# A change to a kernel

A Trainium2 kernel in raw Bass. Each change is traced through the code before it is run; then its result is given, and at the end why.

## The inputs

From the reference program:

~~~python
kernel_name = 'mk_prb_d2_jaxref_r8_b1c2cc'
~~~

The reference program's inputs, by name, type and shape:

~~~text
L0_attn_x: float32 [8, 256, 256]
L0_attn_W: float32 [256, 256]
L0_attn_lam_logit: float32 [4]
L0_attn_eta: float32 [4]
L0_attn_gamma: float32 [256]
L0_attn_beta: float32 [256]
L0_ffn_Wg: float32 [8, 256, 256]
L0_ffn_Wu: float32 [8, 256, 256]
L0_ffn_Wd: float32 [8, 256, 256]
L0_ffn_Ga: float32 [2, 256, 64]
L0_ffn_Gb: float32 [2, 64, 256]
L0_ffn_Ua: float32 [2, 256, 64]
L0_ffn_Ub: float32 [2, 64, 256]
L0_ffn_Da: float32 [2, 256, 64]
L0_ffn_Db: float32 [2, 64, 256]
L0_ffn_Wr: float32 [256, 8]
L0_ffn_temperature: float32 [1]
L1_attn_Wr: float32 [256, 256]
L1_attn_Wk: float32 [256, 256]
L1_attn_Wv: float32 [256, 256]
L1_attn_Wo: float32 [256, 256]
L1_attn_decay: float32 [256]
L1_attn_gn_weight: float32 [256]
L1_attn_gn_bias: float32 [256]
L1_ffn_gate_w: float32 [8, 256]
L1_ffn_expert_w: float32 [8, 256, 256]
L1_ffn_expert_b: float32 [8, 256]
~~~

## The kernel

This version passes the check below. Parts that the changes do not touch are left out, as marked.

~~~python
import math
from contextlib import ExitStack
import numpy as np
import concourse.bass as bass
from concourse import mybir
from concourse.alu_op_type import AluOpType as ALU
F32 = mybir.dt.float32
F32R = mybir.dt.float32r
I32 = mybir.dt.int32
U32 = mybir.dt.uint32
ACT = mybir.ActivationFunctionType
AX = mybir.AxisListType
P = 128
BATCH, TIME, D = 8, 256, 256
E = 8
RANK = 64
LORA = 6
KC = D // P
GB = 2
GT = GB * TIME
TILES = GT // P
GROUPS = BATCH // GB
SCAN_STEP = 5
SCANS = 4
# ... lines 25 to 34 left out
NAMES = [f"gate{ORDER[0]}", f"up{ORDER[0]}"]
for _s in range(1, E):
    NAMES += [f"gate{ORDER[_s]}", f"up{ORDER[_s]}", f"down{ORDER[_s - 1]}"]
    if _s == SCAN_STEP:
        NAMES += ["mix"]
NAMES += [f"down{ORDER[E - 1]}", "r", "k", "v"] + [f"expert{_e}" for _e in range(E)] + ["o"]
WHERE = {name: n for n, name in enumerate(NAMES)}
MATS = len(NAMES)
WHOLE = slice(0, TILES)
# ... lines 44 to 54 stand in the diff
    def __call__(self, instruction):
# ... lines 56 to 63 stand in the diff
            return ctx.enter_context(nc.sbuf_tensor(name, shape, dt))
        def sem(name):
            return ctx.enter_context(nc.semaphore(name))
        w_hi = sb("w_hi", [P, MATS, KC, D], F32R)
        w_lo_at = nc.sbuf_base
        w_lo = sb("w_lo", [P, MATS, KC, D], F32R)
        w_raw = nc.alloc_sbuf_tensor_at("w_raw", [P, MATS, KC * D], F32, offset=w_lo_at)
        routers = sb("routers", [P, 2, KC, 2, E], F32R)
        toep_hi = sb("toep_hi", [P, TIME], F32R)
        toep_lo = sb("toep_lo", [P, TIME], F32R)
# ... lines 74 to 84 stand in the diff
        bias_raw = sb("bias_raw", [P, D])
        mean_w = bias_raw[:, 0:P]
        xres = sb("xres", [P, TILES, D])
        ln = sb("ln", [P, TILES, D])
        xT_hi = sb("xT_hi", [P, KC, GT], F32R)
        xT_lo = sb("xT_lo", [P, KC, GT], F32R)
        y_at = nc.sbuf_base
        sb("y_area", [P, 2, KC, GT])
        yT_hi = nc.alloc_sbuf_tensor_at("yT_hi", [P, KC, GT], F32R, offset=y_at)
# ... lines 94 to 100 stand in the diff
        mid_at = nc.sbuf_base
        mid = sb("mid", [P, KC, GT])
        mid_hi = sb("mid_hi", [P, 2, KC, GT], F32R)
        mid_lo = sb("mid_lo", [P, 2, KC, GT], F32R)
        acc = sb("acc", [P, TILES, D])
        att_hi, att_lo = mid_hi[:, 1, :, :], mid_lo[:, 1, :, :]
        att = ln[:, :, :].rearrange("p (c b) t -> p c b t", c=KC)
        gates_wide = mid[:, 1, 0:TILES * BIAS_K].rearrange("p (t c) -> p t c", t=TILES)
        gatesT = nc.alloc_sbuf_tensor_at("gatesT", [BIAS_K, GT], F32R, offset=mid_at)
        stats0 = sb("stats0", [P, TILES, 6])
        mv0 = sb("mv0", [P, TILES, 2])
        rstd0 = sb("rstd0", [P, TILES])
# ... lines 113 to 115 left out
        shift_h = sb("shift_h", [P, TILES])
# ... lines 117 to 128 left out
        th0 = sb("th0", [P, TILES, E])
        dist = sb("dist", [P, TILES, E])
# ... lines 131 to 137 stand in the diff
        top_f = sb("top_f", [P, TILES, 2])
        picked = sb("picked", [P, TILES, 2, E])
        sums = sb("sums", [P, TILES])
        none_in = sb("none_in", [P, TILES])
        weight0 = sb("weight0", [P, TILES, E])
        logit1 = sb("logit1", [P, TILES, E])
# ... lines 144 to 150 stand in the diff
            for n in ("G0", "U0", "G1", "U1", "D0", "D1", "M0", "M1")]
        GU = [G0, U0, G1, U1]
        DN = [D0, D1]
        MT = [M0, M1]
        LORA_PS = [D0, D1, M0, M1, M0, M1]
        LORA_FACTORS = [(gu_factors, 0), (gu_factors, 0), (gu_factors, RANK), (gu_factors, RANK),
                        (down_factors, 0), (down_factors, 0)]
# ... lines 158 to 165 stand in the diff
        bias_made = sem("bias_made")
        routers_ready = sem("routers_ready")
        routed = sem("routed")
        x_loaded = [sem(f"x_loaded{h}") for h in range(2)]
        stored = sem("stored")
        const_made = sem("const_made")
        lam_tanh = sem("lam_tanh")
        decay_tanh = sem("decay_tanh")
        toep_made = sem("toep_made")
# ... lines 175 to 182 left out
        logit0_ps = sem("logit0_ps")
        logit0_ready = sem("logit0_ready")
        chain_back = sem("chain_back")
        xn_ready = sem("xn_ready")
# ... lines 187 to 194 left out
        scan_stats_ready = sem("scan_stats_ready")
# ... lines 196 to 202 left out
        mid_ready = sem("mid_ready")
        mid_hi_ready = sem("mid_hi_ready")
        mid_lo_ready = sem("mid_lo_ready")
# ... lines 206 to 215 left out
        gates_ready = sem("gates_ready")
# ... lines 217 to 223 left out
        gain_ready = sem("gain_ready")
# ... lines 225 to 231 left out
        def at(g, per, n):
            return g * per + n
        def w_at(tile, name, k, cols=slice(0, D)):
            return tile[:, WHERE[name], k, cols]
        def load_x(eng, g, half):
            rows = x[bass.ds(g * GT + half * 2 * P, 2 * P), :]
            eng.dma_start(xres[:, 2 * half:2 * half + 2, :], rows.rearrange("(t p) d -> p t d", p=P))\
# ... lines 239 to 243 left out
        def _(sp):
            def load_chunk(c):
                first, end = CHUNKS[c]
                sp.dma_start(w_raw[:, first:end, :], weights[:, first:end, :]).then_inc(chunk_loaded[c], 16)
            def load_gu(e):
                rows = slice(e * RANK, (e + 1) * RANK)
                sp.dma_start(gu_factors[rows, :, :], lora_gu[rows, :, :]).then_inc(lora_gu_loaded[e], 16)
# ... lines 251 to 263 stand in the diff
            for c in range(7, len(CHUNKS)):
                load_chunk(c)
            sp.wait_ge(toep_made, 1)
            sp.dma_start(gamma[:, :], gamma_row[:, :].partition_broadcast(P)).then_inc(gamma_loaded, 16)
            def group(g):
                for t in range(TILES):
                    sp.wait_ge(result_ready, at(g, TILES, t + 1) + TILES)
                    sp.dma_start(out[bass.ds(g * GT + t * P, P), :], ln[:, t, :]).then_inc(stored, 16)
            for g in range(GROUPS):
                group(g)
            sp.wait_ge(stored, 16 * TILES * (GROUPS + 1))
        @block.gpsimd
        def _(pool):
# ... lines 277 to 279 left out
            nc.gpsimd.memset(carry_gain[:, 0, :], 0.0).then_inc(const_made, 1)
# ... lines 281 to 284 left out
            nc.gpsimd.affine_select(out=carry_gain[:, 0, :], in_=carry_gain[:, 0, :],
                                    compare_op=ALU.not_equal, fill=1.0, base=0, pattern=[[-1, TIME]],
# ... lines 287 to 292 stand in the diff
            def split_low(first, end):
                for n in range(first, end):
                    pool.wait_ge(high_ready, n + 1)
                    flat = w_lo[:, n, :, :].rearrange("p k d -> p (k d)")
# ... lines 297 to 308 stand in the diff
            row = BIAS_ROWS[1]
            nc.gpsimd.tensor_tensor(bias_w[row:row + E, :], bias_raw[row:row + E, :],
# ... lines 311 to 319 stand in the diff
                    pool.wait_ge(scan_normed, at(g, TILES, t + 1))
                    nc.gpsimd.tensor_tensor(scan_part[:, t, :], scan_part[:, t, :], gamma[:, :], ALU.mult)\
                        .then_inc(scan_scaled, 1)
                pool.wait_ge(down_added, at(g, 2 * E, 2 * SCAN_STEP + 2))
# ... lines 324 to 327 left out
            def att_low(g):
                for c in range(KC):
                    pool.wait_ge(att_hi_ready, at(g, KC, c + 1))
# ... lines 331 to 341 stand in the diff
            def need(name):
                n = WHERE[name] + 1
                if n <= FIRST:
                    pe.wait_ge(first_ready, n)
                else:
                    pe.wait_ge(rest_ready, n - FIRST)
            def passes(out_ap, pairs, first=True, last=True):
                n = 0
                for a_hi, a_lo, b_hi, b_lo in pairs:
                    for a, b in ((a_hi, b_hi), (a_hi, b_lo), (a_lo, b_hi)):
                        ins = nc.tensor.matmul(out_ap, a, b, start=(first and n == 0),
# ... lines 353 to 355 left out
            def lora(i):
                src, row = LORA_FACTORS[i]
                a, b = src[row:row + RANK, 2 * (i % 2), :], src[row:row + RANK, 2 * (i % 2) + 1, :]
                for k in range(KC):
                    ins = nc.tensor.matmul(LORA_PS[i][:, k * D:(k + 1) * D], a[:, k * P:(k + 1) * P], b,
                                           start=True, stop=True)
                ins.then_inc(lora_ps, 1)
            def transpose_x(g):
                for k in range(KC):
# ... lines 365 to 370 stand in the diff
            def router(bank, layer, hi, lo, done):
                for t in range(TILES):
                    cols = slice(t * P, (t + 1) * P)
                    for n, (part, k) in enumerate([(part, k) for part in (hi, lo) for k in range(KC)]):
                        ins = nc.tensor.matmul(bank[:, t * 2 * E:(t + 1) * 2 * E], part[:, k, cols],
                                               routers[:, layer, k, :, :].rearrange("p a e -> p (a e)"),
                                               start=n == 0, stop=n == 2 * KC - 1)
                ins.then_inc(done, 1)
            def scan_input(g):
                need("mix")
                for b in range(GB):
                    for half in range(2):
                        cols = slice((2 * b + half) * P, (2 * b + half + 1) * P)
                        ins = passes(MT[b][:, half * D:(half + 1) * D],
                                     [(xT_hi[:, k, cols], xT_lo[:, k, cols], w_at(w_hi, "mix", k),
                                       w_at(w_lo, "mix", k)) for k in range(KC)])
                    ins.then_inc(z_ps, 1)
            def scan(g):
# ... lines 389 to 391 left out
                passes(M0[:, :], [(*now, yT_hi[:, 0, :], yT_lo[:, 0, :])]).then_inc(h_ps, 1)
                passes(M1[:, :], [(*before, yT_hi[:, 0, :], yT_lo[:, 0, :]),
                                  (*now, yT_hi[:, 1, :], yT_lo[:, 1, :])]).then_inc(h_ps, 1)
            def first_gate_up():
                for up in range(2):
                    n = WHERE[NAMES[up]]
                    cols = slice(0, P)
                    for k in range(KC):
                        pe.wait_ge(high_ready, n + 1)
                        pe.wait_ge(xT_hi_ready, k + 1)
                        nc.tensor.matmul(GU[up][:, :], w_hi[:, n, k, cols], xT_hi[:, k, :], start=k == 0, stop=False)
                    for k in range(KC):
                        pe.wait_ge(first_ready, n + 1)
                        nc.tensor.matmul(GU[up][:, :], w_lo[:, n, k, cols], xT_hi[:, k, :], start=False, stop=False)
                    for k in range(KC):
                        pe.wait_ge(xT_lo_ready, k + 1)
                        ins = nc.tensor.matmul(GU[up][:, :], w_hi[:, n, k, cols], xT_lo[:, k, :], start=False,
                                               stop=k == KC - 1)
                    ins.then_inc(gu_ps, 1)
            def gate_up(g, e, chunks=range(KC)):
                for q in [2 * c + up for c in chunks for up in range(2)]:
                    c, up = q // 2, q % 2
                    if e:
                        pe.wait_ge(mid_ready if up else silu_ready, at(g, 2 * E, 2 * (e - 1) + c + 1))
                    name = f"{'up' if up else 'gate'}{ORDER[e]}"
                    if c == 0:
                        need(name)
                    passes(GU[q][:, :], [(w_at(w_hi, name, k, slice(c * P, (c + 1) * P)),
                                          w_at(w_lo, name, k, slice(c * P, (c + 1) * P)),
                                          xT_hi[:, k, :], xT_lo[:, k, :]) for k in range(KC)])\
                        .then_inc(gu_ps, 1)
            def down(g, e):
                need(f"down{ORDER[e]}")
                pe.wait_ge(mid_lo_ready, at(g, 2 * E, 2 * e + 2))
# ... lines 426 to 454 left out
            def expert_pair(g, job):
# ... lines 456 to 467 left out
                first = WHERE[f"expert{2 * pair}"]
                passes(bank[:, :].rearrange("p (e d) -> p e d", e=2),
                       [(yT_hi[:, k, cols], yT_lo[:, k, cols],
                         w_hi[:, first:first + 2, k, :], w_lo[:, first:first + 2, k, :]) for k in range(KC)])\
                    .then_inc(y_ps, 1)
            def moments(g, step):
# ... lines 474 to 476 left out
                nc.tensor.matmul(D1[:, 4 * step:4 * step + GB], mean_w, src, start=True, stop=True)\
                    .then_inc(moments_ps, 1)
            def transpose_gates(g):
                pe.wait_ge(gates_ready, at(g, 1, 1))
# ... lines 481 to 483 left out
            def project_o(g):
# ... lines 485 to 488 left out
                for t in range(TILES):
                    cols = slice(t * P, (t + 1) * P)
                    o = DN[t // 2][:, (t % 2) * D:(t % 2 + 1) * D]
                    nc.tensor.matmul(o, gatesT[:, cols], bias_w[:, :], start=True, stop=False)
                    ins = passes(o, [(att_hi[:, k, cols], att_lo[:, k, cols], w_at(w_hi, "o", k),
# ... lines 494 to 508 stand in the diff
                    if e == SCAN_STEP + 1:
                        scan(g)
# ... lines 511 to 525 left out
                    if e == SCAN_STEP:
                        pe.wait_ge(lora_added, LORA)
                        scan_input(g)
                    if e == E - 1 and nxt is not None:
# ... lines 530 to 533 left out
                pe.wait_ge(mid_ready, at(g, 2 * E, 2 * E))
                if nxt is not None:
                    pe.wait_ge(xT_lo_ready, at(nxt, KC, KC))
                    gate_up(nxt, 0, [0])
                    pe.wait_ge(down_added, at(g, 2 * E, 2 * E - 1))
                    router(D0, 0, xT_hi, xT_lo, logit0_ps)
                    transpose_y(g)
                    gate_up(nxt, 0, [1])
                    logits(g)
                    pe.wait_ge(silu_ready, at(nxt, 2 * E, 2))
                    pe.wait_ge(mid_ready, at(nxt, 2 * E, 2))
# ... lines 545 to 568 left out
                pe.wait_ge(gain_ready, at(g, 1, 1))
                project_o(g)
                pe.wait_ge(y_added, at(g, JOBS, JOBS))
            for g in range(GROUPS):
                group(g, g + 1 if g < GROUPS - 1 else None)
        @block.scalar
# ... lines 575 to 586 stand in the diff
                else:
                    act.wait_ge(chunk_loaded[CHUNK_OF[n]], 16)
                copy(w_hi[:, n, :, :].rearrange("p k d -> p (k d)"), w_raw[:, n, :]).then_inc(high_ready, 1)
            def x_high(g):
                for k in range(KC):
                    act.wait_ge(xT_ps, at(g, KC, k + 1))
                    copy(xT_hi[:, k, :], MT[k][:, :]).then_inc(xT_hi_ready, 1)
# ... lines 594 to 597 left out
            def silu(g, e, c, mid_used=True):
                act.wait_ge(gu_ps, at(g, 4 * E, 4 * e + 2 * c + 1))
                if mid_used:
                    act.wait_ge(mid_lo_ready, at(g, 2 * E, 2 * (e - 1) + c + 1 if e else 0))
                nc.scalar.activation(mid[:, c, :], GU[2 * c][:, :], ACT.Silu).then_inc(silu_ready, 1)
            def mid_high(g, e, c):
                act.wait_ge(mid_ready, at(g, 2 * E, 2 * e + c + 1))
                copy(mid_hi[:, e % 2, c, :], mid[:, c, :]).then_inc(mid_hi_ready, 1)
            def route_start(g):
                act.wait_ge(logit0_ready, at(g, 1, 1))
                nc.scalar.activation(th0[:, :, :], logit0[:, :, :], ACT.Tanh, scale=0.5).then_inc(route_act, 1)
            def route_exp(g):
                act.wait_ge(route_dve, at(g, 1, 1))
                nc.scalar.activation(th_e[:, 0, :, :], dist[:, :, :], ACT.Tanh, scale=-1.0 / (2 * 0.1))\
                    .then_inc(route_act, 1)
                nc.scalar.activation(th_e[:, 1, :, :], dist[:, :, :], ACT.Tanh, scale=-1.0 / (2 * 0.3))\
                    .then_inc(route_act, 1)
            def scan_norm(g):
                act.wait_ge(scan_stats_ready, at(g, 1, 1))
                for t in range(TILES):
# ... lines 618 to 641 stand in the diff
                    silu(g, e, 1)
# ... lines 643 to 649 stand in the diff
                        for half in range(2):
                            load_x(act, nxt, half)
                    if e == SCAN_STEP:
                        z_high(g)
                if nxt is not None:
                    x_high(nxt)
                    silu(nxt, 0, 0)
                for part, tiles in enumerate([WHOLE] if nxt is not None else HALVES):
# ... lines 658 to 661 left out
                if nxt is not None:
                    mid_high(nxt, 0, 0)
                    route_start(nxt)
                    silu(nxt, 0, 1)
                    mid_high(nxt, 0, 1)
                def tanh_r(c, mid_used, parts=1):
                    act.wait_ge(rkv_ps, at(g, 6, 3 * c + 1 + 6 * (parts - 1)))
                    act.wait_ge(mid_lo_ready, mid_used)
                    nc.scalar.activation(mid[:, c, :], GU[2 * c][:, :], ACT.Tanh, scale=0.5)\
                        .then_inc(r_ready, 1)
                def tanh_gap():
                    act.wait_ge(gap_ready, at(g, 1, 1))
                    nc.scalar.activation(th1[:, :], gap[:, :], ACT.Tanh, scale=0.5).then_inc(th1_ready, 1)
                if nxt is not None:
# ... lines 676 to 685 left out
                act.wait_ge(gain_ready, at(g, 1, 1))
                for c in range(KC):
                    for b in range(GB):
                        nc.scalar.activation(att[:, c, b, :], att[:, c, b, :], ACT.Identity,
                                             scale=gain_g[:, c, b:b + 1], bias=shift_g[:, c, b:b + 1])\
                            .then_inc(normed, 1)
                for c in range(KC):
                    act.wait_ge(normed, at(g, 4, GB * (c + 1)))
                    copy(att_hi[:, c, :], ln[:, 2 * c:2 * c + 2, :].rearrange("p b t -> p (b t)"))\
                        .then_inc(att_hi_ready, 1)
            for g in range(GROUPS):
                group(g, g + 1 if g < GROUPS - 1 else None, split_weights=g == 0)
        @block.vector
        def _(dve):
            v = nc.vector
            setup = Chain(dve, chain_setup)
            front = Chain(dve, chain_front)
# ... lines 703 to 717 left out
            def norm_stats(link, tiles, stats, mv, rstd):
                for t in range(TILES):
                    ins = v.bn_stats(stats[:, t, :], tiles[t])
                norm_end(link, ins, stats, mv, rstd)
            def norm_end(link, last_stats, stats, mv, rstd, tiles=WHOLE):
                link(last_stats)
                carry_wait()
                for t in range(tiles.start, tiles.stop):
                    ins = v.bn_aggr(mv[:, t, :], stats[:, t, :])
                link(ins)
# ... lines 728 to 742 stand in the diff
                    low(xT_lo[:, k, :], MT[k][:, :], xT_hi[:, k, :]).then_inc(xT_lo_ready, 1)
            def z_low(g):
                for b in range(GB):
                    dve.wait_ge(z_hi_ready, at(g, GB, b + 1))
                    low(z_lo[:, :, b, :], halves_of(MT[b]), z_hi[:, :, b, :]).then_inc(z_lo_ready, 1)
            def scan_stats(g):
                dve.wait_ge(h_ps, at(g, 2, 2))
                norm_stats(scan, [MT[t % 2][:, (t // 2) * D:(t // 2 + 1) * D] for t in range(TILES)],
                           stats_h, mv_h, rstd_h)
                v.scalar_tensor_tensor(shift_h[:, :], mv_h[:, :, 0], -1.0, rstd_h[:, :], ALU.mult, ALU.mult)\
                    .then_inc(scan_stats_ready, 1)
            def top_two(link, values):
# ... lines 755 to 763 left out
                link(v.tensor_tensor(picked[:, :, :, :],
                                     expert_id[:, :].unsqueeze(1).unsqueeze(1).broadcast_to([P, TILES, 2, E]),
                                     top_f[:, :, :].unsqueeze(3).broadcast_to([P, TILES, 2, E]), ALU.is_equal))
            def per_tile(a):
                return a.unsqueeze(2).broadcast_to([P, TILES, E])
            def route_start(g, bank=D0):
                dve.wait_ge(logit0_ps, at(g, 1, 1))
                front(v.tensor_scalar(halves[:, :, :, :].rearrange("p t a e -> p (t a e)"),
                                      bank[:, 0:TILES * 2 * E], inv_temp[:, 0:1], None, ALU.mult))
                v.tensor_tensor(logit0[:, :, :], halves[:, :, 0, :], halves[:, :, 1, :], ALU.add)\
                    .then_inc(logit0_ready, 1)
                dve.wait_ge(logit0_ready, at(g, 1, 1))
                front(v.tensor_scalar(zone[:, :, :], logit0[:, :, :], LOWER_LOGIT, None, ALU.is_ge))
                front(v.scalar_tensor_tensor(zone[:, :, :], logit0[:, :, :], 0.0, zone[:, :, :],
                                             ALU.is_le, ALU.mult))
            def route_middle(g):
                dve.wait_ge(route_act, at(g, 3, 1))
                front(v.tensor_scalar(dist[:, :, :], th0[:, :, :], 0.5, 0.5 - CENTER, ALU.mult, ALU.add))
                v.scalar_tensor_tensor(dist[:, :, :], dist[:, :, :], -1.0, dist[:, :, :], ALU.mult, ALU.max)\
                    .then_inc(route_dve, 1)
# ... lines 784 to 796 left out
            def route_end(g):
# ... lines 798 to 811 left out
                if g == 0:
                    ins.then_inc(routed, 1)
                    dve.wait_ge(routed, 1)
                else:
                    front(ins)
            def mid_mul(g, e, chunks=range(KC)):
                for c in chunks:
                    dve.wait_ge(silu_ready, at(g, 2 * E, 2 * e + c + 1))
                    dve.wait_ge(gu_ps, at(g, 4 * E, 4 * e + 2 * c + 2))
                    v.tensor_tensor(mid[:, c, :], mid[:, c, :], GU[2 * c + 1][:, :], ALU.mult)\
                        .then_inc(mid_ready, 1)
            def mid_low(g, e, chunks=range(KC)):
                for c in chunks:
                    dve.wait_ge(mid_hi_ready, at(g, 2 * E, 2 * e + c + 1))
                    low(mid_lo[:, e % 2, c, :], mid[:, c, :], mid_hi[:, e % 2, c, :]).then_inc(mid_lo_ready, 1)
# ... lines 827 to 844 left out
            def y_norm(g, last_stats, tiles=WHOLE):
                norm_end(back, last_stats, stats1, mv1, rstd1, tiles)
                for t in range(tiles.start, tiles.stop):
                    v.tensor_scalar(ln[:, t, :], acc[:, t, :], mv1[:, t, 0:1], rstd1[:, t:t + 1],
                                    ALU.subtract, ALU.mult).then_inc(yn_ready, 1)
            def y_low(g, part=0, tiles=WHOLE):
                cols = slice(tiles.start * P, tiles.stop * P)
                for k in range(KC):
                    dve.wait_ge(yT_hi_ready, at(g, KC, KC * part + k + 1))
                    low(yT_lo[:, k, cols], MT[k][:, cols], yT_hi[:, k, cols]).then_inc(yT_lo_ready, 1)
            def gates_start(g):
# ... lines 856 to 861 left out
                v.tensor_tensor(gap[:, :], top_v[:, :, 0], top_v[:, :, 1], ALU.subtract).then_inc(gap_ready, 1)
# ... lines 863 to 869 left out
            def spread_gates(g):
# ... lines 871 to 875 left out
                low(parts[:, :, 2, :].bitcast(F32R), gates[:, :, :], parts[:, :, 2, :].bitcast(F32R))\
                    .then_inc(gates_ready, 1)
# ... lines 878 to 908 left out
            def moments_end(g):
# ... lines 910 to 915 left out
                v.tensor_tensor(shift_g[:, :, :], norm_b.unsqueeze(2).broadcast_to([P, KC, GB]),
                                shift_g[:, :, :], ALU.subtract).then_inc(gain_ready, 1)
            def pair_add(g, job):
                pair, t = job // TILES, job % TILES
                dve.wait_ge(y_ps, at(g, JOBS, job + 1))
                for i in range(2):
                    if i:
                        back(ins)
                    ins = v.scalar_tensor_tensor(acc[:, t, :], (GU + MT)[job % 6][:, i * D:(i + 1) * D],
                                                 gates[:, t, 2 * pair + i:2 * pair + i + 1], acc[:, t, :],
                                                 ALU.mult, ALU.add)
                ins.then_inc(y_added, 1)
            def result(g):
                dve.wait_ge(y_added, at(g, JOBS, JOBS))
                for t in range(TILES):
                    if t % 2 == 0:
                        dve.wait_ge(proj_ps, at(g, 2, t // 2 + 1))
                    v.tensor_tensor(ln[:, t, :], acc[:, t, :], DN[t // 2][:, (t % 2) * D:(t % 2 + 1) * D],
                                    ALU.add).then_inc(result_ready, 1)
            def make_scan_matrix(scans):
                if 0 in scans:
                    dve.wait_ge(lam_tanh, 1)
                    dve.wait_ge(const_made, 5)
                    setup(v.tensor_scalar(lam[:, 0, :], lam[:, 0, :], 0.5, 0.5, ALU.mult, ALU.add))
                unit, run = carry_gain[:, 0, :], carry_gain[:, 1, :]
                for k in scans:
                    setup(v.tensor_tensor_scan(run, lam[:, 0, k:k + 1].broadcast_to([P, TIME]), unit, 0.0,
                                               ALU.mult, ALU.add))
                    setup(v.scalar_tensor_tensor(gamma[:, :], run, lam[:, 1, k:k + 1],
                                                 gamma[:, :] if k else unit, ALU.mult, ALU.add))
                if SCANS - 1 in scans:
                    setup(v.tensor_copy(toep_hi[:, :], gamma[:, :]))
                    low(toep_lo[:, :], gamma[:, :], toep_hi[:, :]).then_inc(toep_made, 1)
            def make_carry_gain(c):
                if c == 0:
                    dve.wait_ge(toep_made, 1)
                    dve.wait_ge(decay_tanh, 1)
# ... lines 953 to 972 stand in the diff
                dve.wait_ge(lora_ps, i + 1)
                v.tensor_tensor(w_raw[:, n, :], w_raw[:, n, :], LORA_PS[i][:, :], ALU.add).then_inc(lora_added, 1)
            def first_low(n):
# ... lines 976 to 1022 stand in the diff
                    stats = y_add(g, 0)
                    dve.wait_ge(stored, at(g, 16 * TILES, 16 * TILES))
                    y_norm(g, stats, HALVES[0])
                    stats = y_add(g, 1)
                    y_low(g, 0, HALVES[0])
                    y_norm(g, stats, HALVES[1])
                    y_low(g, 1, HALVES[1])
                else:
                    y_add(g, 0)
                    y_norm(g, y_add(g, 1))
                    mid_mul(nxt, 0, [0])
                    y_low(g)
                    route_start(nxt)
                    mid_low(nxt, 0, [0])
                    mid_mul(nxt, 0, [1])
                    mid_low(nxt, 0, [1])
                if nxt is not None:
                    gates_start(g)
                    route_middle(nxt)
# ... lines 1042 to 1057 left out
                if nxt is not None:
                    route_best(nxt)
                result(g)
            for g in range(GROUPS):
                group(g, g + 1 if g < GROUPS - 1 else None, first=g == 0)
def kernel(L0_attn_x, L0_attn_W, L0_attn_lam_logit, L0_attn_eta, L0_attn_gamma, L0_attn_beta, L0_ffn_Wg,
           L0_ffn_Wu, L0_ffn_Wd, L0_ffn_Ga, L0_ffn_Gb, L0_ffn_Ua, L0_ffn_Ub, L0_ffn_Da, L0_ffn_Db, L0_ffn_Wr,
           L0_ffn_temperature, L1_attn_Wr, L1_attn_Wk, L1_attn_Wv, L1_attn_Wo, L1_attn_decay,
# ... lines 1066 to 1068 left out
    a = np.asarray
# ... lines 1070 to 1074 left out
    weights = np.ascontiguousarray(
        np.stack([mats[n] for n in NAMES]).reshape(MATS, KC, P, D).transpose(2, 0, 1, 3).reshape(P, MATS, KC * D))
    def factors(pairs):
        return np.stack([m for first, second in pairs for m in (a(first).T, a(second))], axis=1)
    lora_gu = np.concatenate([factors([(a(L0_ffn_Ga)[e], a(L0_ffn_Gb)[e]), (a(L0_ffn_Ua)[e], a(L0_ffn_Ub)[e])])
                              for e in range(2)], axis=0)
    lora_down = factors([(a(L0_ffn_Da)[e], a(L0_ffn_Db)[e]) for e in range(2)])
# ... lines 1082 to 1099 stand in the diff
    args = [nc.dram_tensor(k, v.shape, mybir.dt.from_np(v.dtype), kind="ExternalInput").ap()
            for k, v in arrays.items()]
    out = nc.dram_tensor("out", (BATCH * TIME, D), F32, kind="ExternalOutput").ap()
    build(nc, *args, out)
    r = run_bass_kernel_spmd(nc, [arrays], core_ids=[0])
    return r.results[0]["out"].reshape(BATCH, TIME, D)
~~~

## The check

Each version is built for the chip and then run in the instruction-level simulator with its race detector on. The run must end, and the outputs must be finite and agree with the reference within bounds. A version can fail by a data race, a semaphore race, a deadlock, NaN or inf, wrong values, a read of memory that it has not written, or a refusal by the build. The simulator fills memory that was never written with NaN and refuses most reads of bytes that still belong to an earlier tile.

## Change 1, to the kernel above

~~~diff
--- before.py
+++ after.py
@@ -44,11 +44,13 @@
 HALVES = (slice(0, TILES // 2), slice(TILES // 2, TILES))
 FIRST = 2
 LORA_NAMES = ("gate0", "up0", "gate1", "up1", "down0", "down1")
-CHUNKS = ((0, 1), (1, 2), (2, 4), (8, 10), (4, 5), (5, 8), (10, 13), (13, 17), (17, 21), (21, 25), (25, 28),
+CHUNKS = ((0, 1), (1, 2), (2, 4), (4, 5), (5, 8), (8, 10), (10, 13), (13, 17), (17, 21), (21, 25), (25, 28),
           (28, 32), (32, 36), (36, 37))
 CHUNK_OF = {n: c for c, (first, end) in enumerate(CHUNKS) for n in range(first, end)}
 assert sorted(CHUNK_OF) == list(range(MATS))
-SPLIT_BY = (8, 11, 13, 18, 22, 27, 33, 37)
+HIGH_BY = (7, 10, 13, 19, 24, 28, 32, MATS)
+WARMUPS = 24
+SMALL = 2 * KC * E + 2 * SCANS + 1 + 3 * KC
 class Chain:
     def __init__(self, eng, sem):
         self.eng, self.sem, self.count = eng, sem, 0
@@ -56,8 +58,7 @@
         self.count += 1
         instruction.then_inc(self.sem, 1)
         self.eng.wait_ge(self.sem, self.count)
-def build(nc, x, weights, lora_gu, lora_down, router, bias, gamma_row, beta_row, lam_row,
-          temp_row, channel_cols, out):
+def build(nc, x, weights, lora_gu, lora_down, small, bias, gamma_row, beta_row, out):
     ctx = ExitStack()
     with ctx:
         def sb(name, shape, dt=F32):
@@ -74,11 +75,13 @@
         gamma = sb("gamma", [P, D])
         beta = sb("beta", [P, D])
         carry_gain = sb("carry_gain", [P, KC, TIME])
-        channel = sb("channel", [P, 3, KC])
+        small_in = sb("small_in", [P, SMALL])
+        router_raw = small_in[:, 0:2 * KC * E].rearrange("p (n e) -> p n e", e=E)
+        lam = small_in[:, 2 * KC * E:2 * KC * E + 2 * SCANS].rearrange("p (a k) -> p a k", a=2)
+        temp = small_in[:, 2 * KC * E + 2 * SCANS:2 * KC * E + 2 * SCANS + 1]
+        channel = small_in[:, SMALL - 3 * KC:SMALL].rearrange("p (n c) -> p n c", n=3)
         decay, norm_w, norm_b = channel[:, 0, :], channel[:, 1, :], channel[:, 2, :]
-        temp = sb("temp", [P, 1])
         inv_temp = sb("inv_temp", [P, 1])
-        lam = sb("lam", [P, 2, SCANS])
         ident = sb("ident", [P, P])
         expert_id = sb("expert_id", [P, E])
         bias_w = sb("bias_w", [BIAS_K, D], F32R)
@@ -94,7 +97,6 @@
         yT_lo = nc.alloc_sbuf_tensor_at("yT_lo", [P, KC, GT], F32R, offset=y_at + KC * GT * 4)
         gu_factors = nc.alloc_sbuf_tensor_at("gu_factors", [P, 4, D], F32, offset=y_at)
         down_factors = nc.alloc_sbuf_tensor_at("down_factors", [RANK, 4, D], F32, offset=y_at + 4 * D * 4)
-        work = nc.alloc_sbuf_tensor_at("work", [P, D], F32, offset=y_at + KC * GT * 4)
         scan_part = nc.alloc_sbuf_tensor_at("scan_part", [P, TILES, D], F32, offset=y_at)
         z_hi = yT_hi[:, :, :].rearrange("p k (b d) -> p k b d", b=GB)
         z_lo = yT_lo[:, :, :].rearrange("p k (b d) -> p k b d", b=GB)
@@ -131,7 +133,6 @@
         zone = sb("zone", [P, TILES, E])
         th_e = sb("th_e", [P, 2, TILES, E])
         den_e = sb("den_e", [P, 2, TILES, E])
-        router_raw = den_e[:, 0, :, :].rearrange("p (n k) e -> p n k e", n=2)
         halves = den_e[:, :, :, :].rearrange("p a (u v) e -> p (a u) v e", v=2)
         top_v = sb("top_v", [P, TILES, 8])
         top_i = sb("top_i", [P, TILES, 8], U32)
@@ -144,7 +145,7 @@
         gap = sb("gap", [P, TILES])
         th1 = sb("th1", [P, TILES])
         top_w = sb("top_w", [P, TILES, 2])
-        gates = sb("gates", [P, TILES, E])
+        gates = small_in[:, 0:TILES * E].rearrange("p (t e) -> p t e", t=TILES)
         carrier = sb("carrier", [1, 1])
         G0, U0, G1, U1, D0, D1, M0, M1 = [
             ctx.enter_context(nc.psum_tensor(n, [P, 512], F32))
@@ -158,8 +159,10 @@
         chunk_loaded = [sem(f"chunk_loaded{n}") for n in range(len(CHUNKS))]
         lora_gu_loaded = [sem(f"lora_gu_loaded{e}") for e in range(2)]
         lora_down_loaded = sem("lora_down_loaded")
-        router_loaded = sem("router_loaded")
-        lam_loaded = sem("lam_loaded")
+        small_loaded = sem("small_loaded")
+        warm_made = sem("warm_made")
+        first_normed = sem("first_normed")
+        shift_first = sem("shift_first")
         beta_loaded = sem("beta_loaded")
         gamma_loaded = sem("gamma_loaded")
         bias_loaded = sem("bias_loaded")
@@ -251,13 +254,16 @@
             sp.sem_inc(stored, 16 * TILES)
             sp.sem_inc(result_ready, TILES)
             load_x(sp, 0, 0)
+            for c in range(3):
+                load_chunk(c)
             load_gu(0)
-            for c in range(4):
+            for c in range(3, 5):
                 load_chunk(c)
+            sp.dma_start(beta[:, :], beta_row[:, :].partition_broadcast(P)).then_inc(beta_loaded, 16)
+            load_chunk(5)
             load_gu(1)
+            load_chunk(6)
             sp.dma_start(down_factors[:, :, :], lora_down[:, :, :]).then_inc(lora_down_loaded, 16)
-            for c in range(4, 7):
-                load_chunk(c)
             sp.wait_ge(bias_made, 1)
             for row in BIAS_ROWS:
                 sp.dma_start(bias_raw[row:row + E, :], bias[:, :]).then_inc(bias_loaded, 16)
@@ -287,6 +293,8 @@
                                     channel_multiplier=1).then_inc(const_made, 1)
             def add_beta(g):
                 pool.wait_ge(xn_ready, at(g, TILES, TILES))
+                if g == 0:
+                    pool.wait_ge(first_normed, 2)
                 for t in range(TILES):
                     last = nc.gpsimd.tensor_tensor(xres[:, t, :], xres[:, t, :], beta[:, :], ALU.add)
                 last.then_inc(beta_added, 1)
@@ -297,12 +305,27 @@
                     nc.gpsimd.tensor_tensor(flat, w_raw[:, n, :],
                                             w_hi[:, n, :, :].rearrange("p k d -> p (k d)").bitcast(F32),
                                             ALU.subtract).then_inc(rest_ready, 1)
-            def split_behind(s, first, end):
-                pool.wait_ge(mid_lo_ready, at(0, 2 * E, 2 * s + 2))
-                split_low(first, end)
-            split_low(FIRST, SPLIT_BY[0])
+            pool.wait_ge(xn_ready, TILES)
+            split_low(2, 4)
+            pool.wait_ge(toep_made, 1)
+            split_low(4, 5)
             pool.wait_ge(beta_loaded, 16)
             add_beta(0)
+            split_low(5, 6)
+            pool.wait_ge(mid_ready, at(0, 2 * E, 2 * 1 + 2))
+            split_low(6, 8)
+            pool.wait_ge(routed, 1)
+            split_low(8, 10)
+            pool.wait_ge(mid_ready, at(0, 2 * E, 2 * 2 + 1))
+            split_low(10, 12)
+            def split_behind(e, first, middle, end):
+                pool.wait_ge(mid_ready, at(0, 2 * E, 2 * e + 1))
+                split_low(first, middle)
+                pool.wait_ge(mid_lo_ready, at(0, 2 * E, 2 * e + 2))
+                split_low(middle, end)
+            split_behind(3, 12, 13, 17)
+            split_behind(4, 17, 19, 20)
+            split_behind(5, 20, 22, 26)
             pool.wait_ge(bias_loaded, 16 * 3)
             nc.gpsimd.tensor_copy(bias_w[:, :], bias_raw[0:BIAS_K, :]).then_inc(bias_made, 1)
             pool.wait_ge(bias_made, 2)
@@ -311,9 +334,10 @@
                                     bias_w[row:row + E, :].bitcast(F32), ALU.subtract).then_inc(bias_made, 1)
             pool.wait_ge(bias_made, 3)
             nc.gpsimd.memset(mean_w, 1.0 / P).then_inc(bias_made, 1)
-            pool.wait_ge(routed, 1)
-            for s in range(1, E - 1):
-                split_behind(s, SPLIT_BY[s - 1], SPLIT_BY[s])
+            pool.wait_ge(mid_ready, at(0, 2 * E, 2 * 6 + 1))
+            split_low(26, 29)
+            pool.wait_ge(scan_stats_ready, 1)
+            split_low(29, 30)
             def scan_add(g):
                 pool.wait_ge(gamma_loaded, 16)
                 for t in range(TILES):
@@ -331,11 +355,16 @@
                     nc.gpsimd.tensor_tensor(att_lo[:, c, :], ln[:, 2 * c:2 * c + 2, :].rearrange("p b t -> p (b t)"),
                                             att_hi[:, c, :].bitcast(F32), ALU.subtract).then_inc(att_lo_ready, 1)
             for g in range(GROUPS):
-                if g < GROUPS - 1:
+                if 0 < g < GROUPS - 1:
                     add_beta(g + 1)
                 scan_add(g)
                 if g == 0:
-                    split_behind(E - 1, SPLIT_BY[E - 2], SPLIT_BY[E - 1])
+                    pool.wait_ge(gates_ready, 1)
+                    split_low(30, 32)
+                    pool.wait_ge(gain_ready, 1)
+                    split_low(32, 36)
+                    add_beta(1)
+                    split_low(36, MATS)
                 att_low(g)
         @block.tensor
         def _(pe):
@@ -365,6 +394,8 @@
                     for t in range(TILES):
                         if k == 0:
                             pe.wait_ge(xn_ready, at(g, TILES, t + 1))
+                            if g == 0 and t >= 2:
+                                pe.wait_ge(first_normed, t - 1)
                         ins = nc.tensor.transpose(MT[k][:, t * P:(t + 1) * P], ln[:, t, k * P:(k + 1) * P],
                                                   ident[:, :])
                     ins.then_inc(xT_ps, 1)
@@ -494,15 +525,18 @@
                                       w_at(w_lo, "o", k)) for k in range(KC)], first=False)
                     if t % 2:
                         ins.then_inc(proj_ps, 1)
+            pe.wait_ge(warm_made, 1)
+            for _ in range(WARMUPS):
+                nc.tensor.matmul(D1[:, :], xT_lo[:, 0, 0:P], xT_lo[:, 0, :], start=True, stop=True)
             pe.wait_ge(const_made, 5)
+            transpose_x(0)
+            first_gate_up()
+            gate_up(0, 0, [1])
+            pe.wait_ge(routers_ready, 1)
+            router(M0, 0, xT_hi, xT_lo, logit0_ps)
             pe.wait_ge(lora_gu_loaded[0], 16)
             for i in (0, 1):
                 lora(i)
-            transpose_x(0)
-            first_gate_up()
-            pe.wait_ge(routers_ready, 1)
-            router(M0, 0, xT_hi, xT_lo, logit0_ps)
-            gate_up(0, 0, [1])
             def group(g, nxt):
                 for e in range(1, E):
                     gate_up(g, e)
@@ -575,12 +609,8 @@
         def _(act):
             def copy(o, i):
                 return nc.scalar.activation(o, i, ACT.Copy)
+            act.dma_start(small_in[:, :], small[:, :]).then_inc(small_loaded, 16)
             load_x(act, 0, 1)
-            act.dma_start(router_raw, router[:, :, :, :]).then_inc(router_loaded, 16)
-            act.dma_start(temp[:, :], temp_row[:, :].partition_broadcast(P)).then_inc(router_loaded, 16)
-            act.dma_start(lam[:, :, :], lam_row[:, :].partition_broadcast(P)).then_inc(lam_loaded, 16)
-            act.dma_start(channel[:, :, :], channel_cols[:, :, :]).then_inc(lam_loaded, 16)
-            act.dma_start(beta[:, :], beta_row[:, :].partition_broadcast(P)).then_inc(beta_loaded, 16)
             def high(n):
                 if NAMES[n] in LORA_NAMES:
                     act.wait_ge(lora_added, LORA_NAMES.index(NAMES[n]) + 1)
@@ -618,24 +648,37 @@
                     nc.scalar.activation(scan_part[:, t, :], MT[t % 2][:, (t // 2) * D:(t // 2 + 1) * D],
                                          ACT.Identity, scale=rstd_h[:, t:t + 1], bias=shift_h[:, t:t + 1])\
                         .then_inc(scan_normed, 1)
+            def first_norm():
+                act.wait_ge(shift_first, 1)
+                for t in (2, 3):
+                    nc.scalar.activation(ln[:, t, :], xres[:, t, :], ACT.Identity, scale=rstd0[:, t:t + 1],
+                                         bias=shift_h[:, t:t + 1]).then_inc(first_normed, 1)
+            act.wait_ge(small_loaded, 16)
+            nc.scalar.activation(lam[:, 0, :], lam[:, 0, :], ACT.Tanh, scale=0.5).then_inc(lam_tanh, 1)
+            nc.scalar.activation(decay, decay, ACT.Tanh, scale=0.5).then_inc(decay_tanh, 1)
             high(0)
             high(1)
+            first_norm()
+            high(2)
             x_high(0)
-            for n in (2, 3, 4):
-                high(n)
+            high(3)
             silu(0, 0, 0, mid_used=False)
-            route_start(0)
+            high(4)
             silu(0, 0, 1, mid_used=False)
             for c in range(KC):
                 mid_high(0, 0, c)
+            high(5)
+            high(6)
+            route_start(0)
+            silu(0, 1, 0)
             route_exp(0)
-            for n in range(5, SPLIT_BY[0]):
+            silu(0, 1, 1)
+            for c in range(KC):
+                mid_high(0, 1, c)
+            for n in range(7, 10):
                 high(n)
-            act.wait_ge(lam_loaded, 16 * 2)
-            nc.scalar.activation(lam[:, 0, :], lam[:, 0, :], ACT.Tanh, scale=0.5).then_inc(lam_tanh, 1)
-            nc.scalar.activation(decay, decay, ACT.Tanh, scale=0.5).then_inc(decay_tanh, 1)
             def group(g, nxt, split_weights=False):
-                for e in range(1, E):
+                for e in range(2 if split_weights else 1, E):
                     if e == SCAN_STEP + 2:
                         scan_norm(g)
                     silu(g, e, 0)
@@ -643,7 +686,7 @@
                     for c in range(KC):
                         mid_high(g, e, c)
                     if split_weights:
-                        for n in range(SPLIT_BY[e - 1], SPLIT_BY[e]):
+                        for n in range(HIGH_BY[e - 1], HIGH_BY[e]):
                             high(n)
                     if e == 2 and nxt is not None:
                         act.wait_ge(down_added, at(g, 2 * E, 2))
@@ -728,15 +771,20 @@
                 rsqrt(link, rstd[:, tiles], mv[:, tiles, 1], LN_EPS, tiles.stop - tiles.start)
             def low(o, i, hi):
                 return v.tensor_tensor(o, i, hi.bitcast(F32), ALU.subtract)
-            def x_norm(g):
+            def x_stats(g):
                 for t in range(TILES):
                     if t % 2 == 0:
                         dve.wait_ge(x_loaded[t // 2], at(g, 16, 16))
                     ins = v.bn_stats(stats0[:, t, :], xres[:, t, :])
-                norm_end(front, ins, stats0, mv0, rstd0)
-                for t in range(TILES):
+                return ins
+            def x_norm(g, last_stats):
+                norm_end(front, last_stats, stats0, mv0, rstd0)
+                if g == 0:
+                    v.scalar_tensor_tensor(shift_h[:, :], mv0[:, :, 0], -1.0, rstd0[:, :], ALU.mult, ALU.mult)\
+                        .then_inc(shift_first, 1)
+                for t in range(2 if g == 0 else TILES):
                     v.tensor_scalar(ln[:, t, :], xres[:, t, :], mv0[:, t, 0:1], rstd0[:, t:t + 1],
-                                    ALU.subtract, ALU.mult).then_inc(xn_ready, 1)
+                                    ALU.subtract, ALU.mult).then_inc(xn_ready, TILES - 1 if g == 0 and t else 1)
             def x_low(g):
                 for k in range(KC):
                     dve.wait_ge(xT_hi_ready, at(g, KC, k + 1))
@@ -953,20 +1001,16 @@
                     setup(v.tensor_scalar(decay, decay, 0.5, 0.5, ALU.mult, ALU.add))
                     setup(v.tensor_scalar(decay, decay, 1e-7, None, ALU.max))
                 p = carry_gain[:, c, :]
-                inverse = work[:, :] if c else carry_gain[:, 1, :]
                 d = decay[:, c:c + 1].broadcast_to([P, TIME - 1])
                 setup(v.memset(p[:, 0:1], 1.0))
                 setup(v.tensor_tensor_scan(p[:, 1:TIME], d, d, 1.0, ALU.mult, ALU.min))
-                setup(v.tensor_scalar(inverse, p, 1e-10, None, ALU.max))
-                setup(v.reciprocal(inverse, inverse))
-                setup(v.tensor_tensor(p, p, inverse, ALU.mult))
+                setup(v.tensor_scalar(p, p, 1e10, 1.0, ALU.mult, ALU.min))
             def split_routers():
-                dve.wait_ge(router_loaded, 16 * 2)
-                setup(v.reciprocal(inv_temp[:, :], temp[:, :]))
-                raw = router_raw[:, :, :, :].rearrange("p n k e -> p (n k) e")
+                dve.wait_ge(small_loaded, 16)
+                setup(v.reciprocal(inv_temp[:, :], temp))
                 hi, lo = [routers[:, :, :, part, :].rearrange("p n k e -> p (n k) e") for part in range(2)]
-                setup(v.tensor_copy(hi, raw))
-                low(lo, raw, hi).then_inc(routers_ready, 1)
+                setup(v.tensor_copy(hi, router_raw))
+                low(lo, router_raw, hi).then_inc(routers_ready, 1)
             def add_lora(i):
                 n = WHERE[LORA_NAMES[i]]
                 dve.wait_ge(chunk_loaded[CHUNK_OF[n]], 16)
@@ -976,47 +1020,51 @@
                 dve.wait_ge(high_ready, n + 1)
                 low(w_lo[:, n, :, :].rearrange("p k d -> p (k d)"), w_raw[:, n, :],
                     w_hi[:, n, :, :].rearrange("p k d -> p (k d)")).then_inc(first_ready, 1)
-            x_norm(0)
+            v.memset(xT_lo[:, 0, :], 0.0).then_inc(warm_made, 1)
+            split_routers()
+            x_norm(0, x_stats(0))
             first_low(0)
+            first_low(1)
             x_low(0)
-            first_low(1)
-            split_routers()
-            mid_mul(0, 0, [0])
-            route_start(0, M0)
-            mid_mul(0, 0, [1])
+            make_scan_matrix(range(SCANS))
+            make_carry_gain(0)
+            mid_mul(0, 0)
             mid_low(0, 0)
-            route_middle(0)
             add_lora(0)
             add_lora(1)
+            route_start(0, M0)
+            mid_mul(0, 1, [0])
+            route_middle(0)
             route_best(0)
+            mid_mul(0, 1, [1])
             def group(g, nxt, first=False):
                 for e in range(1, E):
-                    mid_mul(g, e)
+                    if not (first and e == 1):
+                        mid_mul(g, e, [0])
+                        if first and e == 2:
+                            add_lora(2)
+                            add_lora(3)
+                        if first and e == 3:
+                            add_lora(4)
+                            add_lora(5)
+                        if e == SCAN_STEP - 1 and nxt is not None:
+                            dve.wait_ge(stored, at(g, 16 * TILES, 16 * TILES))
+                            stats = x_stats(nxt)
+                        mid_mul(g, e, [1])
                     mid_low(g, e)
                     if e == 1:
                         route_end(g)
                     if e == SCAN_STEP + 1:
                         scan_stats(g)
-                    if first and e == 1:
-                        add_lora(2)
-                        add_lora(3)
-                    if first and e in (2, 3):
-                        if e == 3:
-                            add_lora(4)
-                            add_lora(5)
-                        make_scan_matrix(range(2 * e - 4, 2 * e - 2))
-                    if first and e == SCAN_STEP:
-                        make_carry_gain(0)
-                    if first and e == E - 1:
-                        make_carry_gain(1)
                     if e == E - 1:
                         dve.wait_ge(scan_added, at(g, TILES, TILES))
                     down_add(g, e - 1)
                     if e == SCAN_STEP - 1 and nxt is not None:
-                        dve.wait_ge(stored, at(g, 16 * TILES, 16 * TILES))
-                        x_norm(nxt)
+                        x_norm(nxt, stats)
                     if e == SCAN_STEP:
                         z_low(g)
+                    if first and e == SCAN_STEP + 1:
+                        make_carry_gain(1)
                 if nxt is not None:
                     x_low(nxt)
                 if nxt is None:
@@ -1082,18 +1130,19 @@
     router = np.stack([a(L0_ffn_Wr).reshape(KC, P, E), a(L1_ffn_gate_w).T.reshape(KC, P, E)]).transpose(2, 0, 1, 3)
     channel = np.stack([a(L1_attn_decay), a(L1_attn_gn_weight), a(L1_attn_gn_bias)]).reshape(3, KC, P)\
         .transpose(2, 0, 1)
+    rows = np.concatenate([a(L0_attn_lam_logit).reshape(-1), a(L0_attn_eta).reshape(-1),
+                           a(L0_ffn_temperature).reshape(-1)])
+    small = np.concatenate([router.reshape(P, -1), np.broadcast_to(rows, (P, rows.size)), channel.reshape(P, -1)],
+                           axis=1)
     arrays = {
         "x": a(L0_attn_x).reshape(BATCH * TIME, D),
         "weights": weights,
         "lora_gu": lora_gu,
         "lora_down": lora_down,
-        "router": router,
+        "small": small,
         "bias": a(L1_ffn_expert_b),
         "gamma_row": a(L0_attn_gamma).reshape(1, D),
         "beta_row": a(L0_attn_beta).reshape(1, D),
-        "lam_row": np.concatenate([a(L0_attn_lam_logit), a(L0_attn_eta)]).reshape(1, 2 * SCANS),
-        "temp_row": a(L0_ffn_temperature).reshape(1, 1),
-        "channel_cols": channel,
     }
     arrays = {k: np.ascontiguousarray(v) for k, v in arrays.items()}
     nc = bacc.Bacc("TRN2", target_bir_lowering=False, num_devices=1)
~~~

### Trace

1. Hunks in order.
- `CHUNKS` is reordered; `HIGH_BY` replaces `SPLIT_BY`; `WARMUPS`, `SMALL` are new.
- `small_in` takes over `router_raw`, `lam`, `temp`, `channel`, and later `gates`; `work` goes.
- Semaphores `small_loaded`, `warm_made`, `first_normed`, `shift_first` are new.
- SP: DMA order; beta moves to SP.
- Pool: `add_beta` gains a wait; `split_low` is spread over new waits; `add_beta(1)` moves.
- PE: warm-ups into D1; `lora(0)`, `lora(1)` go behind the router.
- ACT: one small DMA, early tanh, `first_norm`, a new prologue.
- DVE: `x_stats`/`x_norm` split, a closed form in `make_carry_gain`, a new prologue and group order.
- Host: `small` is packed.

2. Packing. `SMALL` = 32 + 8 + 1 + 6 = 47 floats, 188 bytes. The host concatenates router (32), 4 + 4 + 1 row values and channel (6), matching the slices 0:32, 32:40, 40:41, 41:47. The buffers removed held 24 + 4 + 32 + 128 = 188 bytes, so SBUF does not grow before padding. `split_routers` waits `small_loaded` 16; ACT waits it before both tanh instructions. `lam` and `decay` reach DVE through `lam_tanh` and `decay_tanh`.

3. Does `gates` overwrite `router_raw` too early? Its writer is DVE, after the expert loop. The last router read is `low(lo, router_raw, hi)` with `routers_ready`, which PE waits on before `router(M0, ...)`; DVE then waits `logit0_ps`. Ordered.

4. Warm-ups. `v.memset(xT_lo[:, 0, :], 0.0)` raises `warm_made`; PE waits 1 and reads `[P, P]` and `[P, 512]` of that slice, one bank of output. Nothing reads D1 before `lora(1)` starts it afresh. `x_low` overwrites `xT_lo` after `xT_hi_ready`, which follows `xT_ps`, which follows the warm-ups on PE; the Trainium skill's tensor engine page says matmuls complete in program order. A memset with an F32R destination is the one operand not otherwise seen in print; no rule against it is known.

5. First normalisation. DVE runs t = 0, 1: `xn_ready` goes 1, then 1 + (4 - 1) = 4. PE passes t = 0 at 1 and t = 1 at 2, then t = 2, 3 need `first_normed` 1 and 2. ACT writes ln 2 and 3 after `shift_first`, which follows mv0 and rstd0. `add_beta(0)` waits both `xn_ready` 4 and `first_normed` 2 before writing `xres`. `shift_h` is next written in `scan_stats`, behind `h_ps`, so behind ACT's reads. The increment of 3 comes from a compute instruction; the Trainium skill's overview says compute semaphores count by 1, so a builder check is a small risk.

6. Carry gain. The old value p / max(p, 1e-10) is 1 for p ≥ 1e-10 and p·1e10 below, equal to min(p·1e10, 1). `run` in `carry_gain[:, 1, :]` is finished before `make_carry_gain(1)`; `unit` is finished before `make_carry_gain(0)`, through `toep_made`. Values agree.

7. Prologue cycle? ACT: `high(0)`, `high(1)`, `first_norm` (needs DVE `x_norm`), `high(2)`, `x_high` (needs PE transposes). DVE: `x_norm`, `first_low` 0 and 1, `x_low`, scan matrix, `mid_mul(0, 0)`. Then `add_lora(0)` needs PE lora, which needs only DMA, the router and earlier work. ACT's `route_start(0)` needs `logit0_ready`, set on DVE before `mid_mul(0, 1, [0])`. `route_exp` needs `route_dve`, set before `route_best`. No cycle.

8. Weight order. ACT covers 0..6, 7..9, then by e: 10..12, 13..18, 19..23, 24..27, 28..31, 32..36. Pool covers 2-4, 4, 5, 6-8, 8-10, 10-12, 12, 13-17, 17-19, 19, 20-22, 22-26, 26-29, 29, 30-32, 32-36, 36: contiguous, so `rest_ready` counts right.
First trip: PE `gate_up(0, 1)` needs 2, 3, split after `xn_ready` 4. Middle: `gate_up(0, 4)` needs 11, 12; 12 waits `mid_ready` 7, which `gate_up(0, 3)` supplies. `gate_up(0, 7)` needs 22, behind `mid_lo_ready` 12, from slot 5. No wait asks for its own consumer here.

9. Lora adds. DVE adds 2, 3 inside e = 2 and 4, 5 inside e = 3. `ORDER` is left out; by the old chunk (8, 10), gate0 and up0 seem to sit at 8, 9, and `high(7..9)` comes after `add_lora(1)` in any case. At e = 2, `add_lora(2)` stands before `mid_mul(0, 2, [1])`; PE's place for `lora(2)` to `lora(5)` is left out.

10. Is M0 protected? `router` writes M0, DVE's `route_start(0, M0)` reads it, and `lora(2)` overwrites it. Before, that read preceded `mid_mul(0, 0, [1])`, so the `mid_ready` 2 in `gate_up(0, 1)` covered it. Now the read follows `mid_low(0, 0)` and `add_lora(1)`, so that cover is gone. `mid_ready` 3, from `mid_mul(0, 1, [0])`, still covers it, and `gate_up(0, 2)` waits for it. Whether `lora(2)` stands behind that, or behind `logit0_ready`, is in lines left out. Open, a possible data race.

11. Late pool waits. `split_low(30, 32)` waits `gates_ready`; `split_low(32, 36)`, experts 4 to 7, waits `gain_ready`. All 16 expert jobs must come before or around the printed `pe.wait_ge(gain_ready, ...)`, since only `project_o` and `y_added` follow it. If `moments` is issued ahead of job 8, there is no cycle; if later, PE waits for weights 32.. while Pool waits for moments. That order is left out. Open, a possible deadlock. `add_beta(1)` needs only `xn_ready` 8, given at slot 4 of group 0, and its reader is in group 1. Groups 2 and 3 get theirs at g = 1, 2.

12. Chain split. `x_stats(nxt)` returns its last `bn_stats`; `norm_end` attaches `front` later. Between stand `mid_mul`, `mid_low`, `down_add`; the printed `front` uses are in routing, not there, and `y_norm(g, stats, HALVES[1])` has the same shape. `stored` is waited in the same queue before ln is written. `x_loaded` for group 1 comes from ACT at e = 2, before DVE's e = 4. Closed.

13. Weighing. No certain fault appears in the printed lines. The two open places are the M0 reuse and experts 4 to 7 behind `gain_ready`; the increment of 3 and the F32R memset are smaller. The riskiest printed access, ACT's writes of ln 2 and 3, is closed by `pe.wait_ge(first_normed, t - 1)`. The forecast is a pass, with a data race next.

Verdict before the run: it passes the check (chance of passing: 64 in 100).

### Result

The version was refused by the build.

~~~text
AssertionError: memset: ap has dtype dt.float32r, which MEMSET cannot write (the compiler back end fails NEFF generation with NCC_IXCG864, an ISA check); memset a float32 bitcast of the access pattern instead, ap.bitcast(dt.float32), which fills it with the constant's float32 bits (a float32r matmul truncates the low 12 mantissa bits of whatever the tile holds)
  line 1152, in kernel: build(nc, *args, out)
  line 741, in build: @block.vector
  line 1023, in _: v.memset(xT_lo[:, 0, :], 0.0).then_inc(warm_made, 1)
~~~

## Trying a fix

Step 4 of the trace named this operand: a memset with an F32R destination. The message confirms it: MEMSET cannot write dt.float32r, code NCC_IXCG864, at line 1023, `v.memset(xT_lo[:, 0, :], 0.0)`, a line the change adds. The repair can give the memset a float32 view of the same bytes, which the message itself offers.

~~~diff
--- before.py
+++ after.py
@@ -1021,5 +1021,5 @@
                 low(w_lo[:, n, :, :].rearrange("p k d -> p (k d)"), w_raw[:, n, :],
                     w_hi[:, n, :, :].rearrange("p k d -> p (k d)")).then_inc(first_ready, 1)
-            v.memset(xT_lo[:, 0, :], 0.0).then_inc(warm_made, 1)
+            v.memset(xT_lo[:, 0, :].bitcast(F32), 0.0).then_inc(warm_made, 1)
             split_routers()
             x_norm(0, x_stats(0))
~~~

The bitcast keeps address, extent and value, and zero has no mantissa bits to lose, so the warm-up matmuls still read written zeros. The other printed memsets write float32 tiles. No space or count changes. The build error may have hidden a later one: the increment of 3 on `xn_ready`, the reuse of M0 by `lora(2)`, or experts 4 to 7 behind `gain_ready`. Those keep the chance moderate. Chance of passing: 66 in 100.

The patched version passed the check.

The run confirms that the build accepts the float32 view and that the version passes; the patched version was not run on a chip. The patch cures the fault. It gives up nothing of the change: the warm-ups, `warm_made` and the order of events stay. No other printed memset needs mending. The pass shows no failure from the three risks in the forecast, but no run tested any of those hunks alone.

## Why change 1 failed

The rule that decides the case comes from the builder's message: MEMSET may not write through an access pattern of dtype float32r, while a float32 bitcast of the same bytes is accepted. The tile's declaration, `xT_lo = sb("xT_lo", [P, KC, GT], F32R)`, supplies the refused dtype. Before the change nothing broke the rule: that version passes the check, and the memsets printed there, on `carry_gain` and `mean_w` (a slice of `bias_raw`) and on `p[:, 0:1]`, write float32 tiles.

On a chip. The build refuses this version, so no program exists and nothing reaches a chip.

The trace in hindsight. Step 4 went wrong. It noticed the place, "A memset with an F32R destination is the one operand not otherwise seen in print", and passed over it with "no rule against it is known", taking the absence of a rule for permission. Step 13 then called it "smaller". Its sentence "No certain fault appears in the printed lines" was false, since the refused memset is a printed line, and the forecast of a pass fell with it.

Beforehand, `F32R` in the declaration and the absence of any other printed float32r memset showed an unproven operand. The printed `hi.bitcast(F32)` showed how the kernel turns F32R tiles to float32 when it reads them for ordinary arithmetic. That made a refusal by the build a risk to weigh in earnest, though the rule itself is not printed before the result and so could not be settled from the code.

Step 5 treated the increment of 3 as a builder risk; the patched version keeps it and passes, so that suspicion is closed for this check. Steps 10 and 11 left an M0 race and a deadlock open; the patched version has the same lines and passes, so neither showed in that run.

To carry over. When a change adds a memset, look up the dtype in the tile's declaration: MEMSET cannot write float32r, by the builder's message, and a float32 bitcast of the same bytes is accepted.
